# A change to a kernel

A Trainium2 kernel in raw Bass. Each change is traced through the code before it is run; then its result is given, and at the end why.

## The inputs

From the reference program:

~~~python
kernel_name = 'mk_pixart_seq_d2_seqx_r8_95f3ec'
~~~

The reference program's inputs, by name, type and shape:

~~~text
x: float32 [1, 1024, 128]
cond_1024: float32 [1, 128]
ctx_1024: float32 [1, 6404, 128]
L0_xcond_ada_w: float32 [128, 768]
L0_xcond_ada_b: float32 [768]
L0_xcond_qkv_w: float32 [128, 384]
L0_xcond_qkv_b: float32 [384]
L0_xcond_self_o_w: float32 [128, 128]
L0_xcond_self_o_b: float32 [128]
L0_xcond_norm2_g: float32 [128]
L0_xcond_norm2_b: float32 [128]
L0_xcond_q_w: float32 [128, 128]
L0_xcond_q_b: float32 [128]
L0_xcond_kv_w: float32 [128, 256]
L0_xcond_kv_b: float32 [256]
L0_xcond_cross_o_w: float32 [128, 128]
L0_xcond_cross_o_b: float32 [128]
L0_xcond_mlp_w1: float32 [128, 512]
L0_xcond_mlp_b1: float32 [512]
L0_xcond_mlp_w2: float32 [512, 128]
L0_xcond_mlp_b2: float32 [128]
L1_xcond_Wq: float32 [128, 128]
L1_xcond_bq: float32 [128]
L1_xcond_Wkv: float32 [128, 256]
L1_xcond_bkv: float32 [256]
L1_xcond_Wp: float32 [128, 128]
L1_xcond_bp: float32 [128]
L1_xcond_Wss_q: float32 [128, 256]
L1_xcond_bss_q: float32 [256]
L1_xcond_Wss_kv: float32 [128, 256]
L1_xcond_bss_kv: float32 [256]
~~~

## The kernel

This version passes the check below. Parts that the changes do not touch are left out, as marked.

~~~python
from contextlib import ExitStack
import concourse.bass as bass
from concourse import mybir
ALU = mybir.AluOpType
ACT = mybir.ActivationFunctionType
AX_X = mybir.AxisListType.X
F32 = mybir.dt.float32
BF16 = mybir.dt.bfloat16
P = 128
HEADS = 16
DH = P // HEADS
QN = 1024
QT = QN // P
HALF = 512
CTX = 6404
SCALE = float(DH) ** -0.5
PARTS = 3
BLOCK = 32
MROW = PARTS * BLOCK
KROWS = MROW + PARTS
VW = 32
MCH = 1024
LOOKAHEAD = 3
def ceil_div(a, b):
    return -(-a // b)
def batches(units):
    return [list(range(u, min(u + 4, units))) for u in range(0, units, 4)]
class Attention:
    def __init__(self, name, keys):
        self.name, self.keys = name, keys
        self.kt = ceil_div(keys, P)
        self.units = 2 * self.kt
        self.batches = batches(self.units)
        self.nb = len(self.batches)
        self.max_chunks = [(t, c, min(MCH, keys - c)) for t in range(QT) for c in range(0, keys, MCH)]
        self.per_tile = ceil_div(keys, MCH)
        self.nm = len(self.max_chunks) + 1
        last = self.nb - 3
        self.chunks_at = [[] for _ in range(self.nb)]
        for c in range(self.nm - 1):
            self.chunks_at[c * last // (self.nm - 1)].append(c)
        self.turn_at = last
        self.pieces = [(0, self.kt)] if self.kt < 16 else [(a, min(a + 13, self.kt)) for a in range(0, self.kt, 13)]
        self.loads = PARTS * PARTS * (len(self.pieces) + 1)
        assert self.nb % 2 == 0 and self.units % 2 == 0 and self.nb > LOOKAHEAD
class Chunk:
    def __init__(self, source, first, rows, eps, scale, shift, projections=(), values=None, mlp=False):
        self.source, self.first, self.rows, self.eps = source, first, rows, eps
        self.scale, self.shift = scale, shift
        self.projections, self.values, self.mlp = projections, values, mlp
        self.tiles = [min(P, rows - a) for a in range(0, rows, P)]
BIAS_ROWS = ["L0_xcond_ada_b", "L0_xcond_qkv_b", "L0_xcond_norm2_g", "L0_xcond_norm2_b", "L0_xcond_q_b",
             "L0_xcond_kv_b", "L0_xcond_mlp_b1", "L1_xcond_bq", "L1_xcond_bkv", "L1_xcond_bss_q",
             "L1_xcond_bss_kv", "cond_1024"]
def pixart_program(nc, a, out):
# ... lines 56 to 60 left out
        col[name] = n
        n += size // P
    NCOL = n
    attentions = {n: Attention(n, k) for n, k in (("own", QN), ("cross", CTX), ("last", CTX))}
    dram = {}
    for n, at in attentions.items():
        dram[n, "q"] = nc.dram_tensor(f"{n}_q_parts", (PARTS, P, QN), BF16, kind="Internal").ap()
        dram[n, "k"] = nc.dram_tensor(f"{n}_k_parts", (PARTS, P, at.keys), BF16, kind="Internal").ap()
        dram[n, "o"] = nc.dram_tensor(f"{n}_heads_out", (2, 2, P, QN), F32, kind="Internal").ap()
    with ExitStack() as ctx:
        def sb(name, shape, dt=F32):
            return ctx.enter_context(nc.sbuf_tensor(name, shape, dt))
        sems = {}
        def sem(name):
            if name not in sems:
                sems[name] = ctx.enter_context(nc.semaphore(name))
            return sems[name]
        ps = ctx.enter_context(nc.psum_tensor("ps", [P, 8, HALF], F32))
        S_BANK, O_BANK, M_BANK = 0, 2, 4
        T_BANK, J_BANK, V_BANK = 0, 2, 4
        KTILES = attentions["cross"].kt
        kh = [sb(f"kh{i}", [P, KTILES * P], BF16) for i in range(2)]
        qh = [sb(f"qh{i}", [P, QN], BF16) for i in range(2)]
        v_all = sb("v_all", [P, KTILES, P])
        vh = [sb(f"vh{i}", [P, KTILES, VW]) for i in range(2)]
        probs = sb("probs", [P, 2, 4, HALF])
        heads_out = [sb(f"heads_out{i}", [P, HALF]) for i in range(2)]
        max_part = sb("max_part", [P, QT, ceil_div(CTX, MCH)])
        neg_max = sb("neg_max", [P, QT])
        max_rest = sb("max_rest", [P, QT])
        max_parts = sb("max_parts", [P, PARTS, QT], BF16)
        max_rows = [sb(f"max_rows{i}", [PARTS * QT, P], BF16) for i in range(2)]
# ... lines 93 to 119 left out
        for n, width in (("L0_xcond_ada_w", 6), ("L0_xcond_qkv_w", 3), ("L0_xcond_self_o_w", 1), ("L0_xcond_q_w", 1),
                         ("L0_xcond_kv_w", 2), ("L0_xcond_cross_o_w", 1), ("L0_xcond_mlp_w1", 4),
                         ("L0_xcond_mlp_w2", 4), ("L1_xcond_Wq", 1), ("L1_xcond_Wkv", 2), ("L1_xcond_Wp", 1),
                         ("L1_xcond_Wss_q", 2), ("L1_xcond_Wss_kv", 2)):
# ... lines 124 to 127 left out
        MSA, MLP, SSQ, SSKV = 0, 1, 2, 3
        ab, bq, bk = col["L0_xcond_ada_b"], col["L1_xcond_bss_q"], col["L1_xcond_bss_kv"]
        MODS = [("L0_xcond_ada_w", 0, 1, ab + 0, ab + 1), ("L0_xcond_ada_w", 3, 4, ab + 3, ab + 4),
                ("L1_xcond_Wss_q", 1, 0, bq + 1, bq + 0), ("L1_xcond_Wss_kv", 1, 0, bk + 1, bk + 0)]
        GATES = [2, 5]
        def mod(k):
            return scales[:, k:k + 1], shifts[:, k:k + 1]
# ... lines 135 to 137 left out
        def proj(weights, k, bias, k2, dst, first):
            c = col[bias] + k2
            return (w[weights][:, k, :], cols[:, c:c + 1], dst, first)
        def token_chunks(make):
            return [make(f) for f in range(0, QN, HALF)]
        def ctx_chunks(make):
            return [make(f, min(HALF, CTX - f)) for f in range(0, CTX, HALF)]
        GROUPS = {
# ... lines 146 to 166 left out
        ORDER = ["own", "cross", "mlp", "last"]
        all_chunks = [c for g in ORDER for c in GROUPS[g]]
        loads, ln, pj, vj, mo = 0, 0, 0, 0, 0
# ... lines 170 to 208 left out
        ATT = list(attentions)
        def pipeline(group, normalise, turn, project):
            g = GROUPS[group]
            for s in range(-2, len(g)):
                if normalise and s + 2 < len(g):
                    normalise(g[s + 2])
                if turn and 0 <= s + 1 < len(g):
                    turn(g[s + 1])
                if project and s >= 0:
                    project(g[s])
        def chunk_source(c, t):
            if c.source == "x":
                return x[0:c.tiles[t], c.first // P + t, :]
            return nat[0:c.tiles[t], c.load % 2, t, :]
        def head_pairs(eng, slot):
            with eng.Fori(0, HEADS // 2 - 1) as i:
                slot(2 * i, 0, True, True)
                slot(2 * i + 1, 1, True, True)
            slot(HEADS - 2, 0, True, False)
            slot(HEADS - 1, 1, False, False)
        block = ctx.enter_context(nc.Block())
        @block.sync
        def _(sp):
# ... lines 232 to 236 left out
            for name, t in w.items():
                src = a[name].rearrange("(t p) n -> p t n", p=P) if name == "L0_xcond_mlp_w2" else \
                    a[name].rearrange("p (t n) -> p t n", n=P)
                sp.dma_start(t[:, :, :], src).then_inc(sem("weights_loaded"), 16)
            for n, v in (("gate0", a["L0_xcond_ada_b"][2 * P:3 * P]), ("gate1", a["L0_xcond_ada_b"][5 * P:6 * P]),
                         ("self_o", a["L0_xcond_self_o_b"]), ("cross_o", a["L0_xcond_cross_o_b"]),
                         ("mlp", a["L0_xcond_mlp_b2"]), ("last", a["L1_xcond_bp"])):
                sp.dma_start(wide[n][:, :], v.partition_broadcast(P)).then_inc(sem("wide_loaded"), 16)
            def load_ctx(c):
                if c.source != "ctx":
                    return
                if c.load >= 2:
                    prev = next(d for d in all_chunks if d.source == "ctx" and d.load == c.load - 2)
                    sp.wait_ge(sem("turned"), prev.i + 1)
                s = sem(f"ctx_loaded{c.load % 2}")
                full = c.rows // P
                sp.dma_start(nat[:, c.load % 2, 0:full, :],
                             ctx_dram[c.first:c.first + full * P, :].rearrange("(t p) n -> p t n", p=P)).then_inc(s, 16)
                if c.rows % P:
                    sp.dma_start(nat[0:c.rows % P, c.load % 2, full, :],
                                 ctx_dram[c.first + full * P:c.first + c.rows, :]).then_inc(s, 16)
            def store_parts(c):
                if c.mlp:
                    return
                for k, (_, _, dst, first) in zip(range(c.pj, c.pj_upto), c.projections):
                    sp.wait_ge(sem("parts_ready"), k_ready[k])
                    sp.dma_start(dst[:, :, first:first + c.rows].rearrange("j f n -> f j n"),
                                 kp[:, k % 2, :, 0:c.rows]).then_inc(sem(f"parts_stored{k % 2}"), 16)
            def attention(at):
                S = lambda n: sem(f"{at.name}_{n}")
                q_parts, k_parts, o_dram = (dram[at.name, n] for n in "qko")
                def load_keys(h, p, piece):
                    c0, c1 = piece[0] * P, min(piece[1] * P, at.keys)
                    for j in range(PARTS):
                        for r in range(PARTS):
                            sp.dma_start(kh[p][BLOCK * j + DH * r:BLOCK * j + DH * (r + 1), c0:c1],
                                         k_parts[j, bass.ds(h * DH, DH), c0:c1]).then_inc(S(f"operands{p}"), 16)
                def load_queries(h, p):
                    for j in range(PARTS):
                        for r in range(PARTS):
                            sp.dma_start(qh[p][BLOCK * j + DH * r:BLOCK * j + DH * (r + 1), :],
                                         q_parts[r, bass.ds(h * DH, DH), :]).then_inc(S(f"operands{p}"), 16)
                def store_max(h, p, heads_before):
                    sp.wait_ge(S("heads_stored"), 8 * 16 * heads_before + 16)
                    sp.wait_ge(S("max_free"), at.nm * (h + 1) + 2)
                    for j in range(PARTS):
                        sp.dma_start(qh[p][MROW + j:MROW + j + 1, :].rearrange("o (t q) -> o t q", q=P),
                                     max_rows[p][QT * j:QT * (j + 1), :]).then_inc(S(f"max_loaded{p}"), 16)
                for k, n in enumerate(stores_upto[at.name]):
                    sp.wait_ge(sem(f"parts_stored{k}"), 16 * n)
                sp.wait_ge(sem("zeroed"), 1)
                for h in range(2):
                    load_queries(h, h)
                    for piece in at.pieces:
                        load_keys(h, h, piece)
                store_max(0, 0, 0)
                def slot(h, p, has_next, has_next2):
                    if has_next2:
                        for piece in at.pieces[:-1]:
                            sp.wait_ge(S("scored"), at.units * h + 2 * piece[1])
                            load_keys(h + 2, p, piece)
                    if has_next:
                        store_max(h + 1, 1 - p, h)
                    if has_next2:
                        sp.wait_ge(S("scored"), at.units * (h + 1))
                        load_queries(h + 2, p)
                        load_keys(h + 2, p, at.pieces[-1])
                    sp.wait_ge(S("closed"), h + 1 + 2)
                    for g in range(4):
                        for n in range(2):
                            rows_of = slice(BLOCK * g + DH * n, BLOCK * g + DH * (n + 1))
                            sp.dma_start(o_dram[g // 2, n, bass.ds(h * DH, DH), (g % 2) * HALF:(g % 2 + 1) * HALF],
                                         heads_out[p][rows_of, :]).then_inc(S("heads_stored"), 16)
                head_pairs(sp, slot)
                sp.wait_ge(S("heads_stored"), 8 * 16 * HEADS + 16)
                for g in range(2):
                    for n in range(2):
                        sp.dma_start(nd[:, g, n, :], o_dram[g, n, :, :]).then_inc(S("sums_loaded"), 16)
            pipeline("own", load_ctx, None, store_parts)
            attention(attentions["own"])
# ... lines 317 to 320 left out
            for t in range(2):
                sp.wait_ge(sem("tokens_done"), 2 * len(ATT) - 1 + t)
                sp.dma_start(out_dram[:, 4 * t:4 * t + 4, :], tmp[:, t, :, :]).then_inc(sem("out_stored"), 16)
            sp.wait_ge(sem("out_stored"), 32)
        @block.gpsimd
        def _(pool):
# ... lines 327 to 340 left out
            def attention(at, vj):
                S = lambda n: sem(f"{at.name}_{n}")
                def copy_values(h, p):
                    nc.gpsimd.tensor_copy(vh[p][:, 0:at.kt, 0:DH], v_all[:, 0:at.kt, bass.ds(h * DH, DH)]
                                          ).then_inc(S("values"), 1)
                pool.wait_ge(sem("values_out"), vj)
                copy_values(0, 0)
                copy_values(1, 1)
                def slot(h, p, has_next, has_next2):
                    if has_next2:
                        pool.wait_ge(S("summed"), at.nb * (h + 1) + 2)
                        copy_values(h + 2, p)
                head_pairs(pool, slot)
# ... lines 354 to 357 left out
        def _(act):
# ... lines 359 to 361 left out
            def root(c):
                if c.eps is None:
                    return
                act.wait_ge(sem("variances"), c.norm_upto)
                r = c.tiles[0]
                nc.scalar.activation(sd[0:r, 0:len(c.tiles)], sd[0:r, 0:len(c.tiles)], ACT.Sqrt).then_inc(sem("roots"), 1)
            def evacuate_turned(c):
                act.wait_ge(sem("turned"), c.i + 1)
                if c.i == 0:
                    act.wait_ge(sem("mods_ready"), 3)
                if c.i >= 2:
                    old = all_chunks[c.i - 2]
                    if old.values is not None:
                        act.wait_ge(sem("valued"), old.vj_upto)
                    else:
                        act.wait_ge(sem("projected"), old.pj_upto)
                nc.scalar.activation(h_t[:, c.i % 2, 0:c.rows], ps[:, T_BANK + c.i % 2, 0:c.rows], ACT.Identity,
                                     bias=c.shift, scale=c.scale).then_inc(sem("h_t_ready"), 1)
            def evacuate_projected(c):
# ... lines 381 to 389 left out
                for k, (_, bias, _, _) in zip(range(c.pj, c.pj_upto), c.projections):
# ... lines 391 to 393 left out
                    src = ps[:, J_BANK + k % 2, 0:c.rows]
                    nc.scalar.activation(kf[:, k % 2, 0:c.rows], src, ACT.Identity, bias=bias).then_inc(sem("kf_ready"), 1)
                    nc.scalar.activation(kp[:, k % 2, 0, 0:c.rows], src, ACT.Identity, bias=bias).then_inc(sem("projected_free"), 1)
            def attention(at):
                S = lambda n: sem(f"{at.name}_{n}")
                def exps(h, b):
                    act.wait_ge(S("summed"), at.nb * h + b + 1)
                    for n, u in enumerate(at.batches[b]):
                        act.wait_ge(S("scored"), at.units * h + u + 1)
                        nc.scalar.activation(probs[:, b % 2, n, :], ps[:, S_BANK + u % 2, :], ACT.Exp,
                                             scale=SCALE).then_inc(S("exps"), 1)
                def close(h, p):
                    act.wait_ge(S("summed"), at.nb * (h + 1) + 2)
                    nc.scalar.activation(heads_out[p][:, :], ps[:, O_BANK + p, :], ACT.Copy).then_inc(S("closed"), 1)
                for b in range(LOOKAHEAD):
                    exps(0, b)
                def slot(h, p, has_next, has_next2):
                    for b in range(LOOKAHEAD, at.nb):
                        exps(h, b)
                    if has_next:
                        for b in range(LOOKAHEAD):
                            exps(h + 1, b)
                    close(h, p)
                head_pairs(act, slot)
# ... lines 418 to 425 left out
        def _(dve):
            chain = [0]
            def link(ins):
                chain[0] += 1
                ins.then_inc(sem("dve_chain"), 1)
                dve.wait_ge(sem("dve_chain"), chain[0])
            for i in range(2):
                link(nc.vector.memset(kh[i][:, :], 0.0))
                link(nc.vector.memset(kh[i][MROW:KROWS, 0:CTX], 1.0))
                link(nc.vector.memset(qh[i][:, :], 0.0))
            link(nc.vector.memset(one_cols[:, 0:1], 1.0))
            nc.vector.memset(one_cols[:, 1:2], 0.0).then_inc(sem("zeroed"), 1)
            credit = iter(range(16))
            for at in attentions.values():
                for n, places in (("exps", 2), ("max_free", 2), ("summed", 2), ("closed", 2), ("heads_stored", 16)):
                    k = next(credit)
                    nc.vector.memset(credits[:, k:k + 1], 0.0).then_inc(sem(f"{at.name}_{n}"), places)
            dve.wait_ge(sem("cols_turned"), 1)
            nc.vector.tensor_copy(cols[:, :], ps[:, 0, 0:NCOL]).then_inc(sem("cols_ready"), 1)
            dve.wait_ge(sem("cols_ready"), 1)
            dve.wait_ge(sem("cond_exp"), 1)
            cc = col["cond_1024"]
            link(nc.vector.tensor_scalar_add(silu[:, 1:2], silu[:, 0:1], 1.0))
            link(nc.vector.reciprocal(silu[:, 2:3], silu[:, 1:2]))
            link(nc.vector.tensor_tensor(silu[:, 3:4], silu[:, 2:3], cols[:, cc:cc + 1], ALU.mult))
            nc.vector.tensor_copy(silu_wide[:, :], silu[:, 3:4].broadcast_to([P, P])).then_inc(sem("silu_ready"), 1)
            dve.wait_ge(sem("mods_product"), 1)
            for k, (_, _, _, cb, cs) in enumerate(MODS):
                link(nc.vector.tensor_tensor(shifts[:, k:k + 1], ps[:, 1, k:k + 1], cols[:, cb:cb + 1], ALU.add))
                link(nc.vector.tensor_tensor(scales[:, 4 + k:5 + k], ps[:, 1, 4 + k:5 + k], cols[:, cs:cs + 1], ALU.add))
            nc.vector.tensor_scalar_add(scales[:, 0:4], scales[:, 4:8], 1.0).then_inc(sem("mods_ready"), 1)
            dve.wait_ge(sem("wide_loaded"), 16 * len(wide))
            for k in range(2):
                nc.vector.tensor_tensor(gates[:, k, :], ps[:, 2, k * P:(k + 1) * P], wide[f"gate{k}"][:, :],
# ... lines 460 to 490 left out
            def project(c):
# ... lines 492 to 496 left out
                for k in range(c.pj, c.pj_upto):
                    dve.wait_ge(sem("kf_ready"), k_ready[k])
                    dve.wait_ge(sem("projected_free"), k + 1)
                    r = slice(0, c.rows)
                    link(nc.vector.tensor_tensor(kr[:, k % 2, r], kf[:, k % 2, r], kp[:, k % 2, 0, r], ALU.subtract))
# ... lines 502 to 504 left out
                if c.values is not None:
                    dve.wait_ge(sem("valued"), c.vj + 1)
                    full = c.rows // P
                    t0 = c.first // P
                    src = ps[:, V_BANK + c.vj % 2, :].rearrange("p (t n) -> p t n", n=P)
                    if c.rows % P:
                        dve.wait_ge(sem("pool"), 3)
                        link(nc.vector.tensor_copy(v_all[0:c.rows % P, t0 + full, :], src[0:c.rows % P, full, :]))
                    nc.vector.tensor_copy(v_all[:, t0:t0 + full, :], src[:, 0:full, :]).then_inc(sem("values_out"), 1)
            def product_out(bank, half, bias, gate, done, value):
                src = ps[:, bank, :].rearrange("p (t n) -> p t n", n=P)
                y, xs = tmp[:, half, :, :], x[:, 4 * half:4 * half + 4, :]
                link(nc.vector.tensor_tensor(y, src, wide[bias][:, :].unsqueeze(1).broadcast_to([P, 4, P]), ALU.add))
                if gate is not None:
                    link(nc.vector.tensor_tensor(y, y, gates[:, gate, :].unsqueeze(1).broadcast_to([P, 4, P]), ALU.mult))
                nc.vector.tensor_tensor(y if bias == "last" else xs, y, xs, ALU.add).then_inc(sem(done), 1)
                dve.wait_ge(sem(done), value)
            def attention(at, v_bias, out_bias, gate):
                S = lambda n: sem(f"{at.name}_{n}")
                def reduce_chunk(h, p, c):
                    n = at.nm * h + c
                    t, c0, width = at.max_chunks[c]
                    dve.wait_ge(S("max_scored"), n + 1)
                    src = ps[:, M_BANK + 2 * ((at.nm * p + c) % 2):M_BANK + 2 * ((at.nm * p + c) % 2) + 2, :]
                    nc.vector.tensor_reduce(max_part[:, t, c0 // MCH:c0 // MCH + 1],
                                            src.rearrange("p b n -> p (b n)")[:, 0:width], AX_X, ALU.max
                                            ).then_inc(S("max_free"), 1)
                def split_max(h, p):
                    dve.wait_ge(S("max_free"), at.nm * h + at.nm - 1 + 2)
                    step = 4 * h
                    nc.vector.tensor_reduce(neg_max[:, :], max_part[:, :, 0:at.per_tile], AX_X, ALU.max,
                                            negate=True).then_inc(S("max_steps"), 1)
                    dve.wait_ge(S("max_steps"), step + 1)
                    nc.vector.tensor_copy(max_parts[:, 0, :], neg_max[:, :]).then_inc(S("max_steps"), 1)
                    dve.wait_ge(S("max_steps"), step + 2)
                    nc.vector.tensor_tensor(max_rest[:, :], neg_max[:, :], max_parts[:, 0, :],
                                            ALU.subtract).then_inc(S("max_steps"), 1)
                    dve.wait_ge(S("max_steps"), step + 3)
                    nc.vector.tensor_copy(max_parts[:, 1, :], max_rest[:, :]).then_inc(S("max_steps"), 1)
                    dve.wait_ge(S("max_steps"), step + 4)
                    nc.vector.tensor_tensor(max_parts[:, 2, :], max_rest[:, :], max_parts[:, 1, :],
                                            ALU.subtract).then_inc(S("max_split"), 1)
                    c = at.nm - 1
                    dve.wait_ge(S("max_scored"), at.nm * h + c + 1)
                    b = M_BANK + 2 * ((at.nm * p + c) % 2)
                    nc.vector.tensor_copy(max_rows[p][:, :], ps[0:PARTS * QT, b, 0:P // 2].bitcast(BF16)
                                          ).then_inc(S("max_free"), 1)
                def whole_max(h, p):
                    for c in range(at.nm - 1):
                        reduce_chunk(h, p, c)
                    split_max(h, p)
                whole_max(0, 0)
                def slot(h, p, has_next, has_next2):
                    if has_next:
                        whole_max(h + 1, 1 - p)
                head_pairs(dve, slot)
                dve.wait_ge(S("sums_loaded"), 64)
                link(nc.vector.tensor_tensor(nd[:, 0, :, :], nd[:, 0, :, :], nd[:, 1, :, :], ALU.add))
                link(nc.vector.reciprocal(nd[:, 1, 1, :], nd[:, 0, 1, :]))
                link(nc.vector.tensor_tensor(nd[:, 1, 0, :], nd[:, 0, 0, :], nd[:, 1, 1, :], ALU.mult))
                nc.vector.tensor_scalar_add(nd[:, 0, 0, :], nd[:, 1, 0, :], v_bias).then_inc(sem("attended"), 1)
                for half in range(2):
                    dve.wait_ge(sem("product_out"), 2 * ATT.index(at.name) + 1 + half)
                    product_out(V_BANK + half, half, out_bias, gate, "tokens_done",
                                2 * ATT.index(at.name) + 1 + half)
            def bias_col(name, k):
                return cols[:, col[name] + k:col[name] + k + 1]
# ... lines 572 to 579 left out
        def _(pe):
            pe.wait_ge(sem("rows_loaded"), 16 * len(BIAS_ROWS))
            pe.wait_ge(sem("identities"), 2)
            nc.tensor.transpose(ps[:, 0, 0:NCOL], rows[0:NCOL, :], ident[0:NCOL, 0:NCOL]).then_inc(sem("cols_turned"), 1)
            pe.wait_ge(sem("weights_loaded"), 16 * len(w))
            pe.wait_ge(sem("silu_ready"), 1)
            for k, (name, b, s, _, _) in enumerate(MODS):
# ... lines 587 to 593 left out
            def turn(c):
                if c.eps is not None:
                    pe.wait_ge(sem("normalised"), c.norm_upto)
                else:
                    pe.wait_ge(sem(f"ctx_loaded{c.load % 2}"), ctx_ready[c.i])
                if c.i >= 2:
                    pe.wait_ge(sem("h_t_ready"), c.i - 1)
                for t, r in enumerate(c.tiles):
                    src = xh[0:r, c.i % 2, t, :] if c.eps is not None else chunk_source(c, t)
                    last = nc.tensor.transpose(ps[:, T_BANK + c.i % 2, t * P:t * P + r], src, ident[0:r, 0:r])
                last.then_inc(sem("turned"), 1)
            def project(c):
                pe.wait_ge(sem("h_t_ready"), c.i + 1)
                src = h_t[:, c.i % 2, 0:c.rows]
                if c.mlp:
                    for f in range(4):
                        k = c.pj + f
                        pe.wait_ge(sem("projected_free"), k - 1)
                        nc.tensor.matmul(ps[:, J_BANK + k % 2, :], w["L0_xcond_mlp_w1"][:, f, :], src,
                                         start=True, stop=True).then_inc(sem("projected"), 1)
                    pe.wait_ge(sem("projected_free"), c.pj + 4)
                    pe.wait_ge(sem("values_out"), c.vj - 1)
# ... lines 616 to 633 left out
                    last.then_inc(sem("valued"), 1)
            def attention(at, weights):
                S = lambda n: sem(f"{at.name}_{n}")
                def max_chunk(h, p, c, loaded):
                    t, c0, width = at.max_chunks[c]
                    if c == 0:
                        pe.wait_ge(S(f"operands{p}"), 16 * at.loads * loaded)
                    pe.wait_ge(S("max_free"), at.nm * h + c + 1)
                    b = M_BANK + 2 * ((at.nm * p + c) % 2)
                    for n in range(0, width, HALF):
                        m = min(HALF, width - n)
                        last = nc.tensor.matmul(ps[:, b + n // HALF, 0:m], qh[p][0:MROW, t * P:(t + 1) * P],
                                                kh[p][0:MROW, c0 + n:c0 + n + m], start=True, stop=True)
                    last.then_inc(S("max_scored"), 1)
                def turn_max(h, p):
                    c = at.nm - 1
                    pe.wait_ge(S("max_split"), h + 1)
                    pe.wait_ge(S("max_free"), at.nm * h + c + 1)
                    b = M_BANK + 2 * ((at.nm * p + c) % 2)
                    nc.tensor.transpose(ps[0:PARTS * QT, b, 0:P // 2].bitcast(BF16),
                                        max_parts[:, :, :].rearrange("p j t -> p (j t)"), ident16[:, :]
                                        ).then_inc(S("max_scored"), 1)
                def score(h, p, u):
                    kt, half = u // 2, u % 2
                    pe.wait_ge(S("exps"), at.units * h + u + 1)
                    nc.tensor.matmul(ps[:, S_BANK + u % 2, :], kh[p][0:KROWS, kt * P:(kt + 1) * P],
                                     qh[p][0:KROWS, half * HALF:(half + 1) * HALF], start=True, stop=True
                                     ).then_inc(S("scored"), 1)
                def values(h, p, b):
                    if b == 0:
                        pe.wait_ge(S("values"), h + 1)
                        pe.wait_ge(S("closed"), h + 1)
                    us = at.batches[b]
                    pe.wait_ge(S("exps"), at.units * h + us[-1] + 1 + 2)
                    for n, u in enumerate(us):
                        g = u % 4
                        last = nc.tensor.matmul(ps[BLOCK * g:BLOCK * g + VW, O_BANK + p, :], vh[p][:, u // 2, :],
                                                probs[:, b % 2, n, :], start=(u < 4), stop=(u + 4 >= at.units))
                    last.then_inc(S("summed"), 1)
                for c in range(at.nm - 1):
                    max_chunk(0, 0, c, 1)
                turn_max(0, 0)
                pe.wait_ge(S("max_loaded0"), 16 * PARTS)
                for u in at.batches[0]:
                    score(0, 0, u)
                def slot(h, p, has_next, loaded):
                    q = 1 - p
                    for b in range(at.nb):
                        chunks = at.chunks_at[b] if has_next else []
                        if b + 1 < at.nb:
                            todo = [(h, p, u) for u in at.batches[b + 1]]
                        elif has_next:
                            pe.wait_ge(S(f"max_loaded{q}"), 16 * PARTS * loaded)
                            todo = [(h + 1, q, u) for u in at.batches[0]]
                        else:
                            todo = []
                        for n, one in enumerate(todo):
                            score(*one)
                            lo, hi = (len(chunks) * k // len(todo) for k in (n, n + 1))
                            for c in chunks[lo:hi]:
                                max_chunk(h + 1, q, c, loaded)
                        if has_next and b == at.turn_at:
                            turn_max(h + 1, q)
                        values(h, p, b)
                with pe.Fori(0, HEADS // 2 - 1) as i:
                    slot(2 * i, 0, True, i + 1)
                    slot(2 * i + 1, 1, True, i + 2)
                slot(HEADS - 2, 0, True, HEADS // 2)
                slot(HEADS - 1, 1, False, None)
                pe.wait_ge(sem("attended"), ATT.index(at.name) + 1)
                for half in range(2):
                    for t in range(4):
# ... lines 706 to 709 left out
                if at.name != ATT[-1]:
                    pe.wait_ge(sem("tokens_done"), 2 * ATT.index(at.name) + 2)
            pipeline("own", None, turn, project)
            pe.wait_ge(sem("values_out"), GROUPS["own"][-1].vj_upto)
            attention(attentions["own"], w["L0_xcond_self_o_w"][:, 0, :])
            pipeline("cross", None, turn, project)
            pe.wait_ge(sem("values_out"), GROUPS["cross"][-1].vj_upto)
            attention(attentions["cross"], w["L0_xcond_cross_o_w"][:, 0, :])
            pipeline("mlp", None, turn, project)
# ... lines 719 to 721 left out
_INS = ['x', 'cond_1024', 'ctx_1024', 'L0_xcond_ada_w', 'L0_xcond_ada_b', 'L0_xcond_qkv_w', 'L0_xcond_qkv_b',
# ... lines 723 to 727 left out
_OUT_SHAPE = (1, 1024, 128)
def kernel(**inputs):
# ... lines 730 to 735 left out
    for name in _INS:
        v = _np.ascontiguousarray(inputs[name])
        arrays[f"in_{name}"] = v
        aps[name] = nc.dram_tensor(f"in_{name}", v.shape, _mybir.dt.from_np(v.dtype), kind="ExternalInput").ap()
    out = nc.dram_tensor("out_0", _OUT_SHAPE, _mybir.dt.float32, kind="ExternalOutput").ap()
# ... lines 741 to 744 left out
~~~

## The check

Each version is built for the chip and then run in the instruction-level simulator with its race detector on. The run must end, and the outputs must be finite and agree with the reference within bounds. A version can fail by a data race, a semaphore race, a deadlock, NaN or inf, wrong values, a read of memory that it has not written, or a refusal by the build. The simulator fills memory that was never written with NaN and refuses most reads of bytes that still belong to an earlier tile. The race detector takes semaphore waits and drains, with what follows from them, as order. Queue order serves between TensorE's matmuls and transposes, except in the row-tile case below; on another engine it does not order a compute instruction's write after an earlier compute instruction's read, whatever the distance. It also counts as data races, when nothing orders them, two engines on one PSUM bank and 32-partition quadrant, reads included; two matmuls from different row tiles of one tiling mode into one bank and quadrant; and two Pool instructions in which different Q7 cores both read or both write the same 16 partitions, the cores being counted from each operand's start partition. A wait on an engine's compute instruction covers its earlier compute instructions. Most reads of SBUF or PSUM bytes last written under another tensor's name are refused, padding included.

## Change 1, to the kernel above

~~~diff
--- before.py
+++ after.py
@@ -26,23 +26,32 @@
 def batches(units):
     return [list(range(u, min(u + 4, units))) for u in range(0, units, 4)]
 class Attention:
-    def __init__(self, name, keys):
-        self.name, self.keys = name, keys
+    def __init__(self, name, keys, ahead, turn):
+        self.name, self.keys, self.ahead = name, keys, ahead
         self.kt = ceil_div(keys, P)
         self.units = 2 * self.kt
         self.batches = batches(self.units)
         self.nb = len(self.batches)
-        self.max_chunks = [(t, c, min(MCH, keys - c)) for t in range(QT) for c in range(0, keys, MCH)]
+        self.max_chunks = [(t, c, min(MCH, keys - c)) for c in range(0, keys, MCH) for t in range(QT)]
         self.per_tile = ceil_div(keys, MCH)
-        self.nm = len(self.max_chunks) + 1
-        last = self.nb - 3
-        self.chunks_at = [[] for _ in range(self.nb)]
-        for c in range(self.nm - 1):
-            self.chunks_at[c * last // (self.nm - 1)].append(c)
-        self.turn_at = last
-        self.pieces = [(0, self.kt)] if self.kt < 16 else [(a, min(a + 13, self.kt)) for a in range(0, self.kt, 13)]
-        self.loads = PARTS * PARTS * (len(self.pieces) + 1)
-        assert self.nb % 2 == 0 and self.units % 2 == 0 and self.nb > LOOKAHEAD
+        n = len(self.max_chunks)
+        chunks = lambda dh, a, b: [("chunk", dh, c) for c in range(a, b)]
+        following = lambda dh: chunks(dh + 1, 0, turn) + [("turn", dh, None)] + chunks(dh + 1, turn, ahead)
+        self.first = chunks(0, 0, n) + following(0)
+        self.beside = chunks(1, ahead, n) + following(1)
+        self.beside_last = chunks(1, ahead, n) + [("turn", 1, None)]
+        self.first_turn = self.first.index(("turn", 0, None))
+        self.turn = self.beside.index(("turn", 1, None))
+        self.last_turn = self.beside_last.index(("turn", 1, None))
+        self.small = 2 * keys <= CTX
+        self.max_keys = keys if self.small else 0
+        self.pieces = [(0, self.kt)] if self.small else [(a, min(a + 13, self.kt)) for a in range(0, self.kt, 13)]
+        assert self.nb % 2 == 0 and self.nb > LOOKAHEAD and ahead <= QT
+    def number(self, h, e):
+        return len(self.first) + len(self.beside) * h + e
+    def events_at(self, b, events):
+        n = len(events)
+        return [(e, events[e]) for e in range(n * b // self.nb, n * (b + 1) // self.nb)]
 class Chunk:
     def __init__(self, source, first, rows, eps, scale, shift, projections=(), values=None, mlp=False):
         self.source, self.first, self.rows, self.eps = source, first, rows, eps
@@ -61,7 +70,8 @@
         col[name] = n
         n += size // P
     NCOL = n
-    attentions = {n: Attention(n, k) for n, k in (("own", QN), ("cross", CTX), ("last", CTX))}
+    attentions = {"own": Attention("own", QN, 4, 2), "cross": Attention("cross", CTX, 7, 2),
+                  "last": Attention("last", CTX, 7, 2)}
     dram = {}
     for n, at in attentions.items():
         dram[n, "q"] = nc.dram_tensor(f"{n}_q_parts", (PARTS, P, QN), BF16, kind="Internal").ap()
@@ -81,11 +91,12 @@
         KTILES = attentions["cross"].kt
         kh = [sb(f"kh{i}", [P, KTILES * P], BF16) for i in range(2)]
         qh = [sb(f"qh{i}", [P, QN], BF16) for i in range(2)]
+        qm = [sb(f"qm{i}", [P, QN], BF16) for i in range(2)]
         v_all = sb("v_all", [P, KTILES, P])
         vh = [sb(f"vh{i}", [P, KTILES, VW]) for i in range(2)]
         probs = sb("probs", [P, 2, 4, HALF])
         heads_out = [sb(f"heads_out{i}", [P, HALF]) for i in range(2)]
-        max_part = sb("max_part", [P, QT, ceil_div(CTX, MCH)])
+        max_part = [sb(f"max_part{i}", [P, QT, ceil_div(CTX, MCH)]) for i in range(2)]
         neg_max = sb("neg_max", [P, QT])
         max_rest = sb("max_rest", [P, QT])
         max_parts = sb("max_parts", [P, PARTS, QT], BF16)
@@ -265,20 +276,24 @@
             def attention(at):
                 S = lambda n: sem(f"{at.name}_{n}")
                 q_parts, k_parts, o_dram = (dram[at.name, n] for n in "qko")
-                def load_keys(h, p, piece):
-                    c0, c1 = piece[0] * P, min(piece[1] * P, at.keys)
+                def load_keys(h, p, j0, behind, signal):
+                    c0, c1 = at.pieces[j0][0] * P, min(at.pieces[j0][1] * P, at.keys)
                     for j in range(PARTS):
                         for r in range(PARTS):
-                            sp.dma_start(kh[p][BLOCK * j + DH * r:BLOCK * j + DH * (r + 1), c0:c1],
-                                         k_parts[j, bass.ds(h * DH, DH), c0:c1]).then_inc(S(f"operands{p}"), 16)
-                def load_queries(h, p):
+                            sp.dma_start(kh[p][BLOCK * j + DH * r:BLOCK * j + DH * (r + 1), behind + c0:behind + c1],
+                                         k_parts[j, bass.ds(h * DH, DH), c0:c1]).then_inc(S(signal), 16)
+                def load_queries(h, p, to, signal):
                     for j in range(PARTS):
                         for r in range(PARTS):
-                            sp.dma_start(qh[p][BLOCK * j + DH * r:BLOCK * j + DH * (r + 1), :],
-                                         q_parts[r, bass.ds(h * DH, DH), :]).then_inc(S(f"operands{p}"), 16)
-                def store_max(h, p, heads_before):
+                            sp.dma_start(to[p][BLOCK * j + DH * r:BLOCK * j + DH * (r + 1), :],
+                                         q_parts[r, bass.ds(h * DH, DH), :]).then_inc(S(signal), 16)
+                def load_for_max(h, p):
+                    load_queries(h, p, qm, f"for_max{p}")
+                    if at.small:
+                        load_keys(h, p, 0, at.max_keys, f"for_max{p}")
+                def store_max(p, number, heads_before):
                     sp.wait_ge(S("heads_stored"), 8 * 16 * heads_before + 16)
-                    sp.wait_ge(S("max_free"), at.nm * (h + 1) + 2)
+                    sp.wait_ge(S("max_free"), number + 1 + 2)
                     for j in range(PARTS):
                         sp.dma_start(qh[p][MROW + j:MROW + j + 1, :].rearrange("o (t q) -> o t q", q=P),
                                      max_rows[p][QT * j:QT * (j + 1), :]).then_inc(S(f"max_loaded{p}"), 16)
@@ -286,21 +301,25 @@
                     sp.wait_ge(sem(f"parts_stored{k}"), 16 * n)
                 sp.wait_ge(sem("zeroed"), 1)
                 for h in range(2):
-                    load_queries(h, h)
-                    for piece in at.pieces:
-                        load_keys(h, h, piece)
-                store_max(0, 0, 0)
+                    load_for_max(h, h)
+                    for j in range(len(at.pieces)):
+                        load_keys(h, h, j, 0, f"keys{h}_{j}")
+                    load_queries(h, h, qh, f"queries{h}")
+                store_max(0, at.first_turn, 0)
                 def slot(h, p, has_next, has_next2):
                     if has_next2:
-                        for piece in at.pieces[:-1]:
+                        sp.wait_ge(S("max_scored"), at.number(h, 0))
+                        load_for_max(h + 2, p)
+                        for j, piece in enumerate(at.pieces[:-1]):
                             sp.wait_ge(S("scored"), at.units * h + 2 * piece[1])
-                            load_keys(h + 2, p, piece)
+                            load_keys(h + 2, p, j, 0, f"keys{p}_{j}")
                     if has_next:
-                        store_max(h + 1, 1 - p, h)
+                        store_max(1 - p, at.number(h, at.turn if has_next2 else at.last_turn), h)
                     if has_next2:
                         sp.wait_ge(S("scored"), at.units * (h + 1))
-                        load_queries(h + 2, p)
-                        load_keys(h + 2, p, at.pieces[-1])
+                        load_queries(h + 2, p, qh, f"queries{p}")
+                        j = len(at.pieces) - 1
+                        load_keys(h + 2, p, j, 0, f"keys{p}_{j}")
                     sp.wait_ge(S("closed"), h + 1 + 2)
                     for g in range(4):
                         for n in range(2):
@@ -433,6 +452,7 @@
                 link(nc.vector.memset(kh[i][:, :], 0.0))
                 link(nc.vector.memset(kh[i][MROW:KROWS, 0:CTX], 1.0))
                 link(nc.vector.memset(qh[i][:, :], 0.0))
+                link(nc.vector.memset(qm[i][:, :], 0.0))
             link(nc.vector.memset(one_cols[:, 0:1], 1.0))
             nc.vector.memset(one_cols[:, 1:2], 0.0).then_inc(sem("zeroed"), 1)
             credit = iter(range(16))
@@ -521,18 +541,20 @@
                 dve.wait_ge(sem(done), value)
             def attention(at, v_bias, out_bias, gate):
                 S = lambda n: sem(f"{at.name}_{n}")
-                def reduce_chunk(h, p, c):
-                    n = at.nm * h + c
+                def place(number):
+                    return M_BANK + 2 * (number % 2)
+                def reduce_chunk(number, odd, h, p, c):
                     t, c0, width = at.max_chunks[c]
-                    dve.wait_ge(S("max_scored"), n + 1)
-                    src = ps[:, M_BANK + 2 * ((at.nm * p + c) % 2):M_BANK + 2 * ((at.nm * p + c) % 2) + 2, :]
-                    nc.vector.tensor_reduce(max_part[:, t, c0 // MCH:c0 // MCH + 1],
-                                            src.rearrange("p b n -> p (b n)")[:, 0:width], AX_X, ALU.max
-                                            ).then_inc(S("max_free"), 1)
-                def split_max(h, p):
-                    dve.wait_ge(S("max_free"), at.nm * h + at.nm - 1 + 2)
+                    dve.wait_ge(S("max_scored"), number + 1)
+                    src = ps[:, place(odd):place(odd) + 2, :].rearrange("p b n -> p (b n)")
+                    nc.vector.tensor_reduce(max_part[p][:, t, c0 // MCH:c0 // MCH + 1], src[:, 0:width], AX_X,
+                                            ALU.max).then_inc(S("max_free"), 1)
+                    if c == len(at.max_chunks) - 1:
+                        split_max(number, h, p)
+                def split_max(number, h, p):
+                    dve.wait_ge(S("max_free"), number + 1 + 2)
                     step = 4 * h
-                    nc.vector.tensor_reduce(neg_max[:, :], max_part[:, :, 0:at.per_tile], AX_X, ALU.max,
+                    nc.vector.tensor_reduce(neg_max[:, :], max_part[p][:, :, 0:at.per_tile], AX_X, ALU.max,
                                             negate=True).then_inc(S("max_steps"), 1)
                     dve.wait_ge(S("max_steps"), step + 1)
                     nc.vector.tensor_copy(max_parts[:, 0, :], neg_max[:, :]).then_inc(S("max_steps"), 1)
@@ -544,19 +566,21 @@
                     dve.wait_ge(S("max_steps"), step + 4)
                     nc.vector.tensor_tensor(max_parts[:, 2, :], max_rest[:, :], max_parts[:, 1, :],
                                             ALU.subtract).then_inc(S("max_split"), 1)
-                    c = at.nm - 1
-                    dve.wait_ge(S("max_scored"), at.nm * h + c + 1)
-                    b = M_BANK + 2 * ((at.nm * p + c) % 2)
-                    nc.vector.tensor_copy(max_rows[p][:, :], ps[0:PARTS * QT, b, 0:P // 2].bitcast(BF16)
+                def keep_turned(number, odd, p):
+                    dve.wait_ge(S("max_scored"), number + 1)
+                    nc.vector.tensor_copy(max_rows[p][:, :], ps[0:PARTS * QT, place(odd), 0:P // 2].bitcast(BF16)
                                           ).then_inc(S("max_free"), 1)
-                def whole_max(h, p):
-                    for c in range(at.nm - 1):
-                        reduce_chunk(h, p, c)
-                    split_max(h, p)
-                whole_max(0, 0)
+                def event(number, odd, h, p, what, dh, c):
+                    if what == "chunk":
+                        reduce_chunk(number, odd, h + dh, (p + dh) % 2, c)
+                    else:
+                        keep_turned(number, odd, (p + dh) % 2)
+                for e, (what, dh, c) in enumerate(at.first):
+                    event(e, e, 0, 0, what, dh, c)
                 def slot(h, p, has_next, has_next2):
                     if has_next:
-                        whole_max(h + 1, 1 - p)
+                        for e, (what, dh, c) in enumerate(at.beside if has_next2 else at.beside_last):
+                            event(at.number(h, e), at.number(p, e), h, p, what, dh, c)
                 head_pairs(dve, slot)
                 dve.wait_ge(S("sums_loaded"), 64)
                 link(nc.vector.tensor_tensor(nd[:, 0, :, :], nd[:, 0, :, :], nd[:, 1, :, :], ALU.add))
@@ -634,25 +658,39 @@
                     last.then_inc(sem("valued"), 1)
             def attention(at, weights):
                 S = lambda n: sem(f"{at.name}_{n}")
-                def max_chunk(h, p, c, loaded):
+                def place(number):
+                    return M_BANK + 2 * (number % 2)
+                def max_chunk(number, odd, p, c, loaded):
                     t, c0, width = at.max_chunks[c]
                     if c == 0:
-                        pe.wait_ge(S(f"operands{p}"), 16 * at.loads * loaded)
-                    pe.wait_ge(S("max_free"), at.nm * h + c + 1)
-                    b = M_BANK + 2 * ((at.nm * p + c) % 2)
+                        pe.wait_ge(S(f"for_max{p}"), 16 * PARTS * PARTS * (2 if at.small else 1) * loaded)
+                    if not at.small and t == 0:
+                        for j, (a, b) in enumerate(at.pieces):
+                            if max(c0 - 1, 0) < b * P and a * P < c0 + width and (c0 == 0 or a * P >= c0):
+                                pe.wait_ge(S(f"keys{p}_{j}"), 16 * PARTS * PARTS * loaded)
+                    pe.wait_ge(S("max_free"), number + 1)
+                    k0 = at.max_keys + c0
                     for n in range(0, width, HALF):
                         m = min(HALF, width - n)
-                        last = nc.tensor.matmul(ps[:, b + n // HALF, 0:m], qh[p][0:MROW, t * P:(t + 1) * P],
-                                                kh[p][0:MROW, c0 + n:c0 + n + m], start=True, stop=True)
+                        last = nc.tensor.matmul(ps[:, place(odd) + n // HALF, 0:m], qm[p][0:MROW, t * P:(t + 1) * P],
+                                                kh[p][0:MROW, k0 + n:k0 + n + m], start=True, stop=True)
                     last.then_inc(S("max_scored"), 1)
-                def turn_max(h, p):
-                    c = at.nm - 1
+                def turn_max(number, odd, h):
                     pe.wait_ge(S("max_split"), h + 1)
-                    pe.wait_ge(S("max_free"), at.nm * h + c + 1)
-                    b = M_BANK + 2 * ((at.nm * p + c) % 2)
-                    nc.tensor.transpose(ps[0:PARTS * QT, b, 0:P // 2].bitcast(BF16),
+                    pe.wait_ge(S("max_free"), number + 1)
+                    nc.tensor.transpose(ps[0:PARTS * QT, place(odd), 0:P // 2].bitcast(BF16),
                                         max_parts[:, :, :].rearrange("p j t -> p (j t)"), ident16[:, :]
                                         ).then_inc(S("max_scored"), 1)
+                def event(number, odd, h, p, what, dh, c, loaded):
+                    if what == "chunk":
+                        max_chunk(number, odd, (p + dh) % 2, c, loaded[dh])
+                    else:
+                        turn_max(number, odd, h + dh)
+                def ready(p, loaded):
+                    pe.wait_ge(S(f"queries{p}"), 16 * PARTS * PARTS * loaded)
+                    if at.small:
+                        pe.wait_ge(S(f"keys{p}_0"), 16 * PARTS * PARTS * loaded)
+                    pe.wait_ge(S(f"max_loaded{p}"), 16 * PARTS * loaded)
                 def score(h, p, u):
                     kt, half = u // 2, u % 2
                     pe.wait_ge(S("exps"), at.units * h + u + 1)
@@ -670,36 +708,32 @@
                         last = nc.tensor.matmul(ps[BLOCK * g:BLOCK * g + VW, O_BANK + p, :], vh[p][:, u // 2, :],
                                                 probs[:, b % 2, n, :], start=(u < 4), stop=(u + 4 >= at.units))
                     last.then_inc(S("summed"), 1)
-                for c in range(at.nm - 1):
-                    max_chunk(0, 0, c, 1)
-                turn_max(0, 0)
-                pe.wait_ge(S("max_loaded0"), 16 * PARTS)
+                for e, (what, dh, c) in enumerate(at.first):
+                    event(e, e, 0, 0, what, dh, c, (1, 1))
+                ready(0, 1)
                 for u in at.batches[0]:
                     score(0, 0, u)
-                def slot(h, p, has_next, loaded):
+                def slot(h, p, has_next, has_next2, loaded):
                     q = 1 - p
+                    events = at.beside if has_next2 else at.beside_last if has_next else []
                     for b in range(at.nb):
-                        chunks = at.chunks_at[b] if has_next else []
-                        if b + 1 < at.nb:
-                            todo = [(h, p, u) for u in at.batches[b + 1]]
-                        elif has_next:
-                            pe.wait_ge(S(f"max_loaded{q}"), 16 * PARTS * loaded)
+                        todo = [(h, p, u) for u in at.batches[b + 1]] if b + 1 < at.nb else []
+                        if b + 1 == at.nb and has_next:
+                            ready(q, loaded[1])
                             todo = [(h + 1, q, u) for u in at.batches[0]]
-                        else:
-                            todo = []
-                        for n, one in enumerate(todo):
-                            score(*one)
-                            lo, hi = (len(chunks) * k // len(todo) for k in (n, n + 1))
-                            for c in chunks[lo:hi]:
-                                max_chunk(h + 1, q, c, loaded)
-                        if has_next and b == at.turn_at:
-                            turn_max(h + 1, q)
-                        values(h, p, b)
+                        now = at.events_at(b, events)
+                        for part in range(2):
+                            for one in todo[2 * part:2 * part + 2]:
+                                score(*one)
+                            if part:
+                                values(h, p, b)
+                            for e, (what, dh, c) in (now[:2], now[2:])[part]:
+                                event(at.number(h, e), at.number(p, e), h, p, what, dh, c, loaded)
                 with pe.Fori(0, HEADS // 2 - 1) as i:
-                    slot(2 * i, 0, True, i + 1)
-                    slot(2 * i + 1, 1, True, i + 2)
-                slot(HEADS - 2, 0, True, HEADS // 2)
-                slot(HEADS - 1, 1, False, None)
+                    slot(2 * i, 0, True, True, (None, i + 1, i + 2))
+                    slot(2 * i + 1, 1, True, True, (None, i + 2, i + 2))
+                slot(HEADS - 2, 0, True, False, (None, HEADS // 2, None))
+                slot(HEADS - 1, 1, False, False, None)
                 pe.wait_ge(sem("attended"), ATT.index(at.name) + 1)
                 for half in range(2):
                     for t in range(4):
~~~

### Trace

1. The diff in order, without judgement.
- `Attention`: adds `ahead` and `turn`, reorders `max_chunks` column-first, and replaces `nm`, `chunks_at` and `turn_at` with event lists `first`, `beside`, `beside_last` plus `number` and `events_at`.
- `attentions`: own gets (4, 2); cross and last get (7, 2).
- Buffers: new `qm[2]` bf16, and `max_part` becomes two buffers.
- SP: `operands{p}` is split into `for_max{p}`, `keys{p}_{j}` and `queries{p}`; small attentions load a second key copy at column `max_keys`; `store_max` waits on an event number.
- DVE: memset of `qm`; the reduces, split and turned copy become events; PSUM banks 4–7 go by event parity.
- PE: max matmuls read `qm`; `ready` is added; `slot` interleaves events, with `ready` in the last batch.

2. Constants by hand. Own: keys 1024, kt 8, units 16, nb 4, n 8. `following` has 2 + 1 + 2 = 5 events, `first` 13, `beside` 4 + 5 = 9, `beside_last` 5. `first_turn` = 10, `turn` = 6, `last_turn` = 4. `number(h, e)` = 13 + 9h + e. Cross and last: kt 51, units 102, nb 26, n 56, `first` 64, `beside` 57, `turn` 51, `last_turn` 49. The assert holds: nb is 4 or 26, above 3, and `ahead` is at most 8.

3. Space and legality. `qm` adds 2·1024·2 = 4096 bytes per partition and the second `max_part` 8·7·4 = 224. The total cannot be formed because declarations are left out; the growth is small. `qm[p][0:MROW]` is a 96-row bf16 stationary operand starting at partition 0, like `qh` before it. Rows 24–31 of each block are never loaded, but `link(nc.vector.memset(qm[i][:, :], 0.0))` writes them and SP waits `zeroed` before loading. Own's key copy fills columns 1024–2047 of `kh`, inside 6528. These are defined before they are read.

4. Does the parity of the PSUM places survive the register loop? PE and DVE both pass `at.number(p, e)` as `odd`; the real number differs by `len(beside)` times 2i, which is even. Event k uses bank pair 4–5 or 6–7. PE waits `max_free` >= k + 1, and with two credits that means events 0..k−2 are freed. Both sides use the same place, so the double buffering holds.

5. Are `max_part`, `neg_max` and `max_parts` reused safely? `split_max` first waits `max_free` >= number + 3, which covers every DVE reduce so far. Its steps wait `max_steps` 4h+1 to 4h+4, and four increments occur per head. `max_parts` is rewritten for head h+1 only after DVE has passed `keep_turned` of head h, whose `max_scored` wait orders PE's transpose. This closes at that wait.

6. Is `qm[p]` overwritten too early? SP waits `max_scored` >= `number(h, 0)` before `load_for_max(h + 2, p)`. Head h's chunks all lie in events below that number, so the reads are over. The `for_max{p}` count is 16·9·2·loaded for own, which matches 18 DMAs, and 16·9·loaded for cross.

7. Cross key pieces: tiles 0–13, 13–26, 26–39, 39–51, starting at columns 0, 1664, 3328 and 4992. The condition at t = 0 gives piece 0 for c0 = 0, piece 1 for 1024, none for 2048, piece 2 for 3072, piece 3 for 4096, none after. Every piece is awaited before its first column is read. Chunks of head h+2 in slot h are c = 0..6, all at c0 = 0, needing piece 0, which SP loads after `scored` >= 102h + 26.

8. Cross turn against `ready`: `events_at(b)` covers 57b//26 to 57(b+1)//26. For b = 23 that is 50 and 51, so event 51, the turn, precedes b = 25, where `ready` stands. In `beside_last`, event 49 is the turn; 50·25//26 = 48, so batch 25 holds events 48 and 49. There the turn shares the last batch with `ready`. The order inside the batch therefore matters, so the same question goes to own.

9. Own, slot(0, 0) on the first trip of the loop. `events_at` with n = 9, nb = 4 gives b=0: 0, 1; b=1: 2, 3; b=2: 4, 5; b=3: 6, 7, 8. Event 6 is `("turn", 1, None)`, since `beside` is head 1's chunks 4–7 at 0–3, then two chunks of head 2 at 4 and 5. So the turn for head 1 is in b = 3, the last batch.

10. What does PE execute first in b = 3? The lines are `if b + 1 == at.nb and has_next:` then `ready(q, loaded[1])`, placed before `for part in range(2):`, in which events are issued. `ready(1, 1)` waits `queries1` >= 144 and `keys1_0` >= 144, both met by the initial loads, and then `pe.wait_ge(S(f"max_loaded{p}"), 16 * PARTS * loaded)`, that is `own_max_loaded1` >= 48.

11. Who raises `own_max_loaded1`? Only `store_max` with p = 1. The initial `store_max(0, at.first_turn, 0)` raises `max_loaded0`. In slot 0 SP runs `store_max(1 - p, at.number(h, at.turn ...), h)` = `store_max(1, 19, 0)`, which first waits `heads_stored` >= 16 (met by its credit) and `max_free` >= 19 + 1 + 2 = 22.

12. Can `max_free` reach 22 without event 19? It starts at 2 and DVE adds one per event in order, so 22 needs events 0..19. Event 19 is `keep_turned`, which waits `max_scored` >= 20, raised by PE's `turn_max` for number 19. PE issues that after `ready`. Events issued before b = 3 are 0..18, so `max_scored` stops at 19 and `max_free` at 21.

13. Could another path release it? PE's instruction stream runs its waits in program order, and the transpose sits behind the unmet wait in the same stream. SP is stuck at 22 and issues no later DMA. DVE is stuck on `max_scored` 20. ACT runs out of `scored`; Pool waits on `summed`. No credit is given to `max_loaded1`. The cycle is PE `ready` → SP `store_max` → DVE `keep_turned` → PE `turn_max`.

14. Does the cycle depend on timing? No: counts and program order fix it. The old code put the turn at `turn_at = nb − 3` = 1 for own, two batches before the last. The left-out lines cannot add to `own_max_loaded1` in any way the printed code shows.

15. Does anything fail before slot 0, batch 3? The `first` events on PE and DVE agree one for one: eight chunks, two of head 1, the turn at number 10, two more. `store_max(0, 10, 0)` waits `max_free` 13, met after event 10. `ready(0, 1)` follows the whole `first` list, so it is released. `score` and `values` keep their waits on `exps`, `closed` and `values`. No unordered access appears on this stretch.

16. Weighing: the buffer, parity and count checks close, and the cycle in own's first slot is met on every schedule. The `beside_last` order in cross is the same fault, met later. The forecast is a hang in the first attention, with PE waiting for max rows that its own later transpose must produce.

Verdict before the run: it deadlocks (chance of passing: 3 in 100).

### Result

The version deadlocked.

~~~text
DeadlockException: Deadlock detected!
simulate(): machine quiescent with 7 timeline(s) still parked — deadlock:
  Core 0: DVE waits for PE, PE waits for SP, SP waits for DVE.
  The program has branches, so an instruction said to be still to come may never run.
  Core 0: DVE is stuck at I-5494 (TensorCopy, kernel.py:571): own_max_scored (Sem117) is 19 and must be >= 20. PE I-7942 (Matmult, kernel.py:675) adds 1 on each pass of its loop, and PE is stuck in that loop at I-14422; 22 more instructions would add to it.
  Core 0: PE is stuck at I-14422 (FusedRegOps, just before kernel.py:697): own_max_loaded1 (Sem118) is 0 and must be >= 48. SP I-226 (DMACopy, kernel.py:298) would add 16, but SP is stuck at it; 5 more instructions would add to it.
  Core 0: SP is stuck at I-226 (DMACopy, kernel.py:298): own_max_free (Sem115) is 21 and must be >= 22. DVE I-5448 (TensorReduce, kernel.py:550) adds 1 on each pass of its loop, and DVE is stuck in that loop at I-5494; 22 more instructions would add to it.
  Core 0: PL is stuck at I-14377 (FusedRegOps, just before kernel.py:363): own_summed (Sem171) is 5 and must be >= 6. PE I-7964 (Matmult, kernel.py:708) adds 1 on each pass of its loop, and PE is stuck in that loop at I-14422; 15 more instructions would add to it.
  Core 0: ACT is stuck at I-1874 (Activation, kernel.py:422): own_scored (Sem119) is 16 and must be >= 17. PE I-7931 (Matmult, kernel.py:697) adds 1 on each pass of its loop, and PE is stuck in that loop at I-14422; 59 more instructions would add to it.
~~~

## Trying a fix

Steps 10 to 12 found it: PE holds in `ready` on own_max_loaded1 (0 of 48), SP on own_max_free (21 of 22), DVE on own_max_scored (19 of 20). A repair must issue the turn before `ready`; the same lines serve `beside_last`, cross's batch 25 included.

~~~diff
--- before.py
+++ after.py
@@ -719,8 +719,11 @@
                     for b in range(at.nb):
                         todo = [(h, p, u) for u in at.batches[b + 1]] if b + 1 < at.nb else []
+                        now = at.events_at(b, events)
                         if b + 1 == at.nb and has_next:
+                            for e, (what, dh, c) in now:
+                                event(at.number(h, e), at.number(p, e), h, p, what, dh, c, loaded)
+                            now = []
                             ready(q, loaded[1])
                             todo = [(h + 1, q, u) for u in at.batches[0]]
-                        now = at.events_at(b, events)
                         for part in range(2):
                             for one in todo[2 * part:2 * part + 2]:
~~~

PE now issues number 19 before `ready`, so `max_free` reaches 22 and SP can store the rows. Event order, numbers and banks stay. Spreading events over `nb - 1` batches instead would put own's event 4 before units 10 and 11 are scored, which `closed`, and so SP's next `load_for_max`, needs. `values` now waits behind `ready`, but SP's store needs only the previous head closed. A hidden race in later attentions remains the main risk. Chance of passing: 86 in 100.

The patched version passed the check.

The run confirms that issuing the last batch's events before `ready` cures the deadlock; the patched version was not run on a chip. `cross`'s `beside_last` passed within this run, not alone. The patch gives up interleaving the last batch's events with the next head's scores. One word of the forecast is wrong: "`values` now waits behind `ready`"; it already did so in the failing version.

## Why change 1 failed

The deciding rule: an engine's stream stops at an unmet wait, so an instruction whose result that wait needs, through whatever engines, has to be issued before it. The Trainium skill's page on debugging hangs lists unsatisfiable semaphore waits as a usual cause, so a hang is to be expected on a chip too. Before the change, `turn_at = last`, nb - 3, kept the turn out of the last batch.

The trace in hindsight. The verdict before the run was right. Steps 9 to 12 decided it and hold: the message shows the cycle and counts that they derived. Step 13 also matches the parked ACT and Pool waits.

Steps 8 and 16 named the same fault in `cross`'s `beside_last`, with the turn at event 49 in batch 25. The failing version stopped before reaching it. In the patched version the turn is still in that batch, but is issued ahead of `ready`, and the run passed.

Step 3's space question is settled, since the kernel was built and simulated. Step 14 rests partly on left-out lines, and the message bears it out.

To carry over. When events that one engine issues are redistributed over batches, compute for each size and each event list which batch holds the producer, and check that it is issued before the same engine's wait on what other engines derive from it.
